# A change to a kernel

A Trainium2 kernel in raw Bass. Each change is traced through the code before it is run; then its result is given, and at the end why.

## The inputs

The reference program's inputs, by name, type and shape:

~~~text
L0_attn_x: float32 [8, 512, 128]
L0_attn_ln_g: float32 [128]
L0_attn_ln_b: float32 [128]
L0_attn_w_xproj: float32 [128, 192]
L0_attn_w_dt: float32 [64, 128]
L0_attn_b_dt: float32 [128]
L0_attn_A_log: float32 [128, 64]
L0_attn_D_ssm: float32 [128]
L0_attn_w_ssm_out: float32 [128, 128]
L0_attn_wq: float32 [128, 128]
L0_attn_wk: float32 [128, 32]
L0_attn_wv: float32 [128, 32]
L0_attn_wo: float32 [128, 128]
L0_attn_rel_bias: float32 [65, 16]
L0_attn_w_wm: float32 [128, 128]
L0_attn_b_wm: float32 [128]
L0_attn_episodic: float32 [1, 512, 16]
L0_attn_w_dc1: float32 [16, 64]
L0_attn_b_dc1: float32 [64]
L0_attn_w_dc2: float32 [64, 128]
L0_attn_b_dc2: float32 [128]
L0_attn_w_imp: float32 [128, 1]
L0_attn_b_imp: float32 [1]
L0_attn_w_conv: float32 [128, 4]
L0_attn_b_conv: float32 [128]
L0_ffn_kernel: float32 [128, 128]
L0_ffn_bias: float32 [128]
L0_ffn_a: float32 [128, 16]
L0_ffn_b: float32 [16, 128]
~~~

## The kernel

This version passes the check below. Parts that the changes do not touch are left out, as marked.

~~~python
from contextlib import ExitStack
import concourse.bass as bass
from concourse import mybir
F32 = mybir.dt.float32
BF16 = mybir.dt.bfloat16
ALU = mybir.AluOpType
ACT = mybir.ActivationFunctionType
AX = mybir.AxisListType
NB = 8
L = 512
D = 128
NT = L // 128
H, KVH, HD = 16, 4, 8
REP = H // KVH
W = 32
NBLK = L // W
HALO = W
LP = L + 2 * HALO
# ... lines 19 to 25 left out
MASKED = -1.0e9
BIG = 3.0e38
UNITS = D // 2
PAIRS = UNITS // 2
GROUPS = UNITS // 4
RW_ATTN, RW_SSM, RW_CONV, RW_MEM, MEM_MIX = 0.2, 0.45, 0.15, 0.2, 0.3
# ... lines 32 to 64 stand in the diff
    return SCORES_AT.get(s - lag)
def memory_tile_at(s, lag):
    fam, name = JOB_AT.get(s - lag, ("", ""))
    return int(name[2]) if name[:2] == "es" else None
LN = {n: i + 1 for i, n in enumerate(
    ["stats", "aggr", "ve", "nm", "r", "nb", "vr", "vrr", "ve2", "r2", "xa", "xn"])}
# ... lines 71 to 75 left out
N_PARTS_DMA = 9
SP = {n: i + 1 for i, n in enumerate(
    ["abs", "relu", "exp", "sum", "ln", "lost", "log1p", "dt", "u", "hi", "r", "mid", "lo"])}
N_SP = len(SP)
CV = {n: i + 1 for i, n in enumerate(["v", "tanh", "cs"])}
N_CV = len(CV)
# ... lines 82 to 89 stand in the diff
    ctx = ExitStack()
    with ctx:
        def sb(name, shape, dt=F32):
            return ctx.enter_context(nc.sbuf_tensor(name, shape, dt))
        def sem(name):
            return ctx.enter_context(nc.semaphore(name))
        bank = [ctx.enter_context(nc.psum_tensor(f"bank{i}", [128, 512], F32)) for i in range(8)]
        uP, yP, sP, ptP, jobP = bank[0:4], bank[4], bank[5], bank[6], bank[7]
        ident = sb("ident", [128, 128])
# ... lines 99 to 107 left out
        wq_s = sb("wq_s", [D, H * HD])
        wv_s = sb("wv_s", [D, KVH * HD])
        wk_s = sb("wk_s", [D, KVH * HD])
        wo_p = sb("wo_p", [128, REP, D])
# ... lines 112 to 153 left out
        xaT = [sb(f"xaT{p}", [D, LP]) for p in range(2)]
        xnT = sb("xnT", [D, L])
        B2 = [sb(f"B2_{p}", [128, L]) for p in range(2)]
        C2 = [sb(f"C2_{p}", [128, L]) for p in range(2)]
        sp_e, sp_r = (t[:, :, :].rearrange("p t d -> p (t d)") for t in (xn, xa))
# ... lines 159 to 165 stand in the diff
        dt_rows = nc.dram_tensor("dt_rows", [2, D, L], F32, kind="Internal").ap()
        decay = sb("decay", [128, POOL_Q, L])
# ... lines 168 to 175 stand in the diff
        hst = sb("hst", [128, 4, L])
        prod = sb("prod", [128, 8, L])
        yT = sb("yT", [D, L])
        s_sb = sb("s_sb", [128, 2, KVH, 3 * W])
        nmax = sb("nmax", [128, 2, KVH])
        prob = sb("prob", [128, 4, KVH, 3 * W])
        psum_r = sb("psum_r", [128, 4, KVH])
        pinv = sb("pinv", [128, 4, KVH])
        probT = sb("probT", [3 * W, KVH, 128])
        ao4 = sb("ao4", [128, REP, L])
# ... lines 186 to 190 left out
        mprobT = sb("mprobT", [128, 4, L])
        epiT, hidT, decT = mprobT[0:CD, 0, :], mprobT[0:64, 1, :], mprobT[:, 2, :]
        cv_v = sb("cv_v", [D, L])
        cv_a = sb("cv_a", [D, L])
        cs = sb("cs", [D, L])
        fT = sb("fT", [D, L])
# ... lines 197 to 204 left out
        zT, z = fT, outb
        x_in = [sem(f"x_in{i}") for i in range(2)]
        w_first, w_in = sem("w_first"), sem("w_in")
        a_in = sem("a_in")
        rel_out, bias_in = sem("rel_out"), sem("bias_in")
        bias_done = sem("bias_done")
        pool_zeros = sem("pool_zeros")
        w_scaled = sem("w_scaled")
        const_ready = sem("const_ready")
        pt_clean = sem("pt_clean")
        init = sem("init")
        u_ready = sem("u_ready")
        exp_done, dbx_done, scan_done = sem("exp_done"), sem("dbx_done"), sem("scan_done")
        prod_done, red_done, y_started, y_evac = sem("prod_done"), sem("red_done"), sem("y_started"), sem("y_evac")
        s_ready, s_max = sem("s_ready"), sem("s_max")
        p_exp, p_inv, p_norm = sem("p_exp"), sem("p_inv"), sem("p_norm")
        pt_ready, pt_evac, pv_ready, ao_evac = sem("pt_ready"), sem("pt_evac"), sem("pv_ready"), sem("ao_evac")
# ... lines 222 to 233 stand in the diff
        INDEX = {"p": PRE, "m": MEM, "t": TAIL}
        def wait(eng, s, value):
            if isinstance(value, int) and value <= 0:
                return
            eng.wait_ge(s, value)
        def job_count(fam, B, name):
            return B * COUNT[fam] + INDEX[fam][name] + 1
        def column(v):
            return v.rearrange("(p a) -> p a", a=1)
        def job_bank(front, name):
            return bank[4 + PRE[name] % 4] if front else jobP
        def wait_job(eng, fam, B, name):
            wait(eng, ready[fam], job_count(fam, B, name))
        def run_batches(eng, front, body, tail):
            front(0, 0)
            body(0, 0)
            with eng.Fori(0, (NB - 2) // 2) as k:
# ... lines 251 to 254 left out
        def first(B):
            return isinstance(B, int) and B == 0
        def last(B):
            return isinstance(B, int) and B == NB - 1
        INIT = {n: i + 1 for i, n in enumerate(
            ["A_t", "A_e", "A_n", "rel_t", "rel_c",
             "epi_t", "epi_c", "hid", "gelu", "dec", "dec_c", "dec_s", "dec_t", "dec_m",
# ... lines 262 to 279 stand in the diff
            return x_sb[:, bass.ds(B, 1), :, :].rearrange("p a t d -> p (a t) d")
        def softplus_step(eng, B, name):
            steps = {"log1p": (sp_l, sp_l, sp_t, ALU.subtract),
                     "dt": (dtv, sp_l, sp_r, ALU.add),
                     "u": (uv, dtv, xnT, ALU.mult)}
            o, a, b, op = steps[name]
            wait(eng, sp_step, B * N_SP + SP[name] - 1)
            eng.tensor_tensor(o[:, :], a[:, :], b[:, :], op).then_inc(sp_step, 1)
        def part_step(eng, B, name):
            wait(eng, sp_step, B * N_SP + SP[name] - 1)
            if name == "r":
                eng.tensor_tensor(res[:, :], uv[:, :], parts[:, 0, :], ALU.subtract).then_inc(sp_step, 1)
            else:
                eng.tensor_tensor(parts[:, 2, :], res[:, :], parts[:, 1, :], ALU.subtract).then_inc(sp_step, 1)
        def spread_parts(eng, B, p, part):
            wait(eng, sp_step, B * N_SP + SP[("hi", "mid", "lo")[part]])
            for c in range(POOL_Q):
                eng.dma_start(spread[p][32 * part:32 * part + 32, c, :],
                             parts[32 * c:32 * c + 32, part, :]).then_inc(parts_in, 16)
        block = ctx.enter_context(nc.Block())
        @block.sync
        def _(sp):
# ... lines 302 to 306 left out
            for dst, src in ((g_col, column(ln_g)), (b_col, column(ln_b)), (w_dti[:, :], w_xproj[:, 0:DTR]),
# ... lines 308 to 311 left out
                sp.dma_start(dst, src).then_inc(w_first, 16)
                n += 1
                if n == 2:
                    for j in range(2):
                        sp.dma_start(alog2[:, j, :], A_log).then_inc(a_in, 16)
            assert n == N_FIRST_DMA
            sp.dma_start(rel_raw[:, :], rel_bias).then_inc(a_in, 16)
            for b in range(1, NB):
                x_load(b)
            sp.wait_ge(init, INIT["rel_c"])
            sp.dma_start(rel_dram, relpad[:, :].unsqueeze(1).to_broadcast([H, W, RELPAD])).then_inc(rel_out, 16)
            sp.wait_ge(rel_out, 16)
            flat = rel_dram.rearrange("h q k -> (h q k)")
            for v in range(3):
                for r in range(REP):
                    src = bass.AP(flat.tensor, flat.offset + r * W * RELPAD + W,
                                  [[RELPAD - 1, W], [REP * W * RELPAD, KVH], [1, 3 * W]])
                    sp.dma_start(bias3[r * W:(r + 1) * W, v, :, :], src).then_inc(bias_in, 16)
            def store_rows(B, p):
                wait(sp, sp_step, B * N_SP + SP["u"])
                sp.dma_start(dt_rows[p], dtv[:, :]).then_inc(rows_out, 16)
                sp.dma_start(u_rows[p], uv[32 * POOL_Q:32 * POOL_Q + 32, :]).then_inc(urows_out, 16)
            def widen_u(B, p, m):
                wait(sp, scan_done, B * UNITS + 8 * (m - U_SLOTS) + 8)
                if m == 0:
                    wait(sp, urows_out, (B + 1) * 16)
                flat = u_rows.rearrange("a d t -> (a d t)")
                for j in range(2):
                    row = p * 32 + 4 * m + j
                    src = bass.AP(flat.tensor, flat.offset + row * L, [[0, 64], [2 * L, 2], [1, L]])
                    sp.dma_start(uwide[m % U_SLOTS][64 * j:64 * j + 64, :, :], src).then_inc(uwide_in[m % U_SLOTS], 16)
            def widen(B, p, m):
                wait(sp, exp_done, B * UNITS + 2 * (m - SLOTS) + 2)
                if m == 0:
                    wait(sp, rows_out, (B + 1) * 16)
                flat = dt_rows.rearrange("a d t -> (a d t)")
                for j in range(2):
                    row = p * D + 64 * (m % 2) + 2 * (m // 2) + j
                    src = bass.AP(flat.tensor, flat.offset + row * L, [[0, 64], [32 * L, 2], [1, L]])
                    sp.dma_start(wide[m % SLOTS][64 * j:64 * j + 64, :, :], src).then_inc(wide_in[m % SLOTS], 16)
            def body(B, p):
                for m in range(UNIT_PAIRS):
                    if m + SLOTS < UNIT_PAIRS:
                        widen(B, p, m + SLOTS)
                    elif not last(B):
                        widen(B + 1, 1 - p, m + SLOTS - UNIT_PAIRS)
                    if m % 4 == 3:
                        if m // 4 + U_SLOTS < GROUPS // 2:
                            widen_u(B, p, m // 4 + U_SLOTS)
                        elif not last(B):
# ... lines 362 to 378 stand in the diff
                                 (wconv_s[:, :], w_conv),
                                 (epi[:, :, :], episodic[0].rearrange("(c p) k -> p c k", p=128)),
                                 (w_dc1_s[:, :], w_dc1), (bdc1_col[:, :], column(b_dc1)), (w_dc2_s[:, :], w_dc2),
                                 (wf[:, :], ffn_w), (fa[:, :], ffn_a), (fb[:, :], ffn_b),
                                 (bias_row[:, :, :], ffn_bias.rearrange("(a b n) -> a b n", a=1, b=1).to_broadcast([1, NT, D])),
                                 (w_ssm[:, :], w_ssm_out), (w_x[:, :], w_wm)):
                    sp.dma_start(dst, src).then_inc(w_in, 16)
                    n += 1
                sp.wait_ge(const_ready, 2)
                for g in range(KVH):
                    sp.dma_start(wo_p[32 * g:32 * g + HD, :, :],
                                 wo[g * REP * HD:(g + 1) * REP * HD, :].rearrange("(r h) e -> h r e", r=REP)) \
# ... lines 391 to 422 stand in the diff
                sp.dma_start(dst.rearrange("(t p) d -> p t d", p=128), outb[:, :, :]).then_inc(out_done, 16)
            run_batches(sp, front, body, store)
            sp.wait_ge(out_done, 16 * NB + 1)
        @block.scalar
        def _(act):
# ... lines 428 to 434 left out
            nc.scalar.activation(A_rep[:, :], A_rep[:, :], ACT.Copy, scale=-1.0).then_inc(init, 1)
            act.wait_ge(init, INIT["rel_t"])
            act.wait_ge(const_ready, 1)
            nc.scalar.activation(relpad[:, W:W + 2 * W + 1], jobP[0:H, 0:2 * W + 1], ACT.Copy,
                                 scale=-1.0).then_inc(init, 1)
            def setup_step(s):
                if s == 0:
                    act.wait_ge(w_in, 16 * N_W_DMA)
                    act.wait_ge(init, INIT["epi_t"])
                    nc.scalar.activation(epiT, jobP[0:CD, :], ACT.Copy).then_inc(init, 1)
# ... lines 445 to 447 left out
                if s == 2:
# ... lines 449 to 451 left out
                    nc.scalar.activation(decTs[:, :], decT, ACT.Copy, scale=float(D) ** -0.5).then_inc(init, 1)
                if s == 3:
                    act.wait_ge(init, INIT["dec_t"])
                    nc.scalar.activation(dec_m[:, :, :].rearrange("p c d -> p (c d)"), jobP[:, :], ACT.Copy,
                                         scale=RW_MEM * MEM_MIX).then_inc(init, 1)
                    nc.scalar.activation(wf_abs[:, :], wf[:, :], ACT.Abs).then_inc(init, 1)
                if s == 5:
                    act.wait_ge(init, INIT["w_bc"])
                    nc.scalar.activation(wsc[:, 0:1], jobP[:, 0:1], ACT.Copy).then_inc(init, 1)
                if s == 6:
                    act.wait_ge(init, INIT["fa_t"])
                    nc.scalar.activation(faT[:, :], jobP[0:RANK, 0:D], ACT.Copy).then_inc(init, 1)
            def ln_apply(B):
                wait(act, ln_step, B * N_LN + LN["r2"])
                for t in range(NT):
                    ins = nc.scalar.activation(xa[:, t, :], xin(B)[:, t, :], ACT.Identity, bias=nb[:, t:t + 1],
                                               scale=rr[:, t:t + 1])
                ins.then_inc(ln_step, 1)
            def normalise2(B):
                wait(act, l2_step, B * N_L2 + L2["nb"])
                wait(act, out_done, B * 16 + 1)
                for t in range(NT):
                    ins = nc.scalar.activation(z[:, t, :], x1[:, t, :], ACT.Identity, bias=nbz[:, t:t + 1],
                                               scale=rz[:, t:t + 1])
                ins.then_inc(l2_step, 1)
            def scale_xn(B):
                wait(act, ln_step, B * N_LN + LN["xa"])
# ... lines 479 to 487 stand in the diff
                    ins = nc.scalar.activation(xnT[:, :], job[:, :], ACT.Identity, bias=b_col, scale=g_col)
                elif name == "dti":
                    ins = nc.scalar.activation(dti[:, :], job[0:DTR, :], ACT.Copy)
                elif name in "BC":
                    ins = nc.scalar.activation((B2 if name == "B" else C2)[p][:, :], job[:, :], ACT.Copy)
                elif name == "dtpre":
                    nc.scalar.activation(sp_e[:, :], job[:, :], ACT.Abs, bias=bdt_col).then_inc(sp_step, 1)
                    nc.scalar.activation(sp_r[:, :], job[:, :], ACT.Relu, bias=bdt_col).then_inc(sp_step, 1)
                    act.wait_ge(sp_step, B * N_SP + SP["relu"])
# ... lines 497 to 511 stand in the diff
                nc.scalar.activation(sp_e[:, :], sp_e[:, :], ACT.Exp, scale=-1.0).then_inc(sp_step, 1)
            def softplus_logs(B):
                wait(act, sp_step, B * N_SP + SP["sum"])
                nc.scalar.activation(sp_l[:, :], sp_e[:, :], ACT.Ln, bias=1.0).then_inc(sp_step, 1)
            def high_parts(B):
                wait(act, parts_in, B * 16 * N_PARTS_DMA)
                wait(act, sp_step, B * N_SP + SP["u"])
                nc.scalar.activation(parts[:, 0, :], uv[:, :], ACT.Copy).then_inc(sp_step, 1)
            def mid_parts(B):
                wait(act, sp_step, B * N_SP + SP["r"])
                nc.scalar.activation(parts[:, 1, :], res[:, :], ACT.Copy).then_inc(sp_step, 1)
            def front(B, p):
                ln_apply(B)
                scale_xn(B)
                for name in PRE:
                    if name == "B":
                        softplus_exp(B)
# ... lines 529 to 534 stand in the diff
                for part in (1, 2):
                    spread_parts(act, B, p, part)
                for s in range(AHEAD):
                    unit_exp(B, s)
            def unit_exp(B, s):
                i, q = divmod(s, 4)
# ... lines 541 to 546 left out
                nc.scalar.activation(to, wide[m % SLOTS][:, s % 2, :], ACT.Exp,
                                     scale=A_rep[:, g:g + 1]).then_inc(exp_done, 1)
            def y_copy(B):
                wait(act, red_done, (B + 1) * GROUPS)
                nc.scalar.activation(yT[:, :], yP[:, :], ACT.Copy).then_inc(y_evac, 1)
            def probabilities(B, k, half):
                if half == 0:
                    wait(act, s_max, B * NBLK + k + 1)
                    wait(act, pt_ready, B * NBLK + k - 3)
                for g in (2 * half, 2 * half + 1):
# ... lines 557 to 561 left out
            def probT_copy(B, k):
                wait(act, pt_ready, B * NBLK + k + 1)
                wait(act, pv_ready, B * NBLK + k)
                nc.scalar.activation(probT[:, :, :].rearrange("p g t -> p (g t)"), ptP[0:3 * W, :], ACT.Copy) \
                    .then_inc(pt_evac, 1)
            def ao_copy(B, k):
                wait(act, pv_ready, B * NBLK + k + 1)
                if k == 0:
                    wait(act, ready["t"], B * N_TAIL - N_TAIL + 1)
                nc.scalar.activation(ao4[:, :, k * W:(k + 1) * W],
                                     ptP[:, 0:128].rearrange("p (r q) -> p r q", r=REP), ACT.Copy).then_inc(ao_evac, 1)
            def mem_exp(B, t):
# ... lines 574 to 580 left out
                act.sem_inc(done["m"], 1)
            def mem_diag(B, t):
                wait(act, m_inv, B * NT + t + 1)
                nc.scalar.activation(mdiag[:, t % 2, :], ident[:, :], ACT.Copy, scale=minv[:, t:t + 1]).then_inc(m_diag, 1)
            def memT_copy(B, t):
# ... lines 586 to 588 left out
                nc.scalar.activation(mprobT[:, :, t * 128:(t + 1) * 128],
                                     jobP[:, :].rearrange("p (c t) -> p c t", c=4), ACT.Copy).then_inc(done["m"], 1)
            def conv_bias(B):
                wait_job(act, "m", B, "conv")
# ... lines 593 to 595 left out
            def conv_tanh(B):
                nc.scalar.activation(cv_a[:, :], cv_v[:, :], ACT.Tanh, scale=0.5).then_inc(cv_step, 1)
            def proj_copy(B):
                wait_job(act, "t", B, "proj")
                nc.scalar.activation(fT[:, :], jobP[:, :], ACT.Identity, bias=bwm_s[:, :]).then_inc(done["t"], 1)
            def zT_copy(B):
                wait_job(act, "t", B, "zT")
                nc.scalar.activation(zT[:, :], jobP[:, :], ACT.Copy).then_inc(done["t"], 1)
# ... lines 604 to 614 left out
            def body(B, p):
                for s in range(UNITS):
# ... lines 617 to 629 left out
                    for half in range(2):
                        k = block_at(s, EXP_LAG[half])
                        if k is not None:
                            probabilities(B, k, half)
# ... lines 634 to 639 left out
                    t = memory_tile_at(s, M_EXP_LAG)
                    if t is not None:
                        mem_exp(B, t)
                    t = memory_tile_at(s, M_DIAG_LAG)
                    if t is not None:
# ... lines 645 to 650 stand in the diff
                        if s == AT["ln_apply"]:
                            ln_apply(B + 1)
                        if s == AT["scale_xn"]:
                            scale_xn(B + 1)
                        if s == AT["softplus_exp"]:
                            softplus_exp(B + 1)
                        if s == AT["softplus_logs"]:
                            softplus_logs(B + 1)
                        if s == AT["high"]:
# ... lines 660 to 667 left out
            run_batches(act, front, body, tail)
        @block.tensor
        def _(pe):
            mm = nc.tensor.matmul
# ... lines 672 to 675 left out
            pe.wait_ge(const_ready, 1)
            pe.wait_ge(a_in, 16 * 3)
            nc.tensor.transpose(jobP[:, 0:D], alog2[:, :, :].rearrange("p j n -> p (j n)"), ident[:, :]).then_inc(init, 1)
            pe.wait_ge(init, INIT["A_n"])
            nc.tensor.transpose(jobP[0:H, 0:2 * W + 1], rel_raw[:, :], ident[0:2 * W + 1, 0:2 * W + 1]).then_inc(init, 1)
            pe.wait_ge(init, INIT["rel_c"])
            pe.wait_ge(w_first, 16 * N_FIRST_DMA)
            def setup_step(s):
                if s == 0:
                    pe.wait_ge(w_in, 16 * N_W_DMA)
                    wait(pe, done["p"], job_count("p", 0, "v"))
                    transposes([epi[:, c, :] for c in range(4)], CD, 128).then_inc(init, 1)
                if s == 1:
                    pe.wait_ge(init, INIT["epi_c"])
                    mm(jobP[0:64, :], w_dc1_s[:, :], epiT, start=True, stop=True).then_inc(init, 1)
                if s == 2:
                    pe.wait_ge(init, INIT["gelu"])
                    mm(jobP[:, :], w_dc2_s[:, :], hidT, start=True, stop=True).then_inc(init, 1)
# ... lines 694 to 696 left out
                if s == 4:
                    pe.wait_ge(init, INIT["w_max"])
                    nc.tensor.transpose(jobP[0:1, 0:D], wmax[:, :], ident[:, :]).then_inc(init, 1)
                if s == 5:
                    pe.wait_ge(init, INIT["w_max1"])
                    mm(jobP[:, 0:1], ones_row[:, :], wmax1[:, :], start=True, stop=True).then_inc(init, 1)
                if s == 6:
                    pe.wait_ge(init, INIT["w_q3"])
                    nc.tensor.transpose(jobP[0:RANK, 0:D], fa[:, :], ident[:, :]).then_inc(init, 1)
                if s == 7:
                    pe.wait_ge(init, INIT["fa_c"])
                    mm(jobP[:, 0:D], faT[:, :], fb[:, :], start=True, stop=True).then_inc(init, 1)
# ... lines 709 to 712 left out
            def fill(fam, B, name):
                if before[0] is not None:
                    f, b, n = before[0]
                    wait(pe, done[f], job_count(f, b, n))
            def filled(ins, fam, B, name):
                ins.then_inc(ready[fam], 1)
                before[0] = (fam, B, name)
            def pre_job(name, B, p, front=False):
                job = job_bank(front, name)
                if not front:
                    fill("p", B, name)
                elif PRE[name] >= 4:
                    pe.wait_ge(done["p"], PRE[name] - 3)
                if name == "xaT":
                    wait(pe, ln_step, B * N_LN + LN["xa"])
                    ins = transposes([xa[:, t, :] for t in range(NT)], 128, 128, job)
                elif name == "xnT":
                    wait(pe, ln_step, B * N_LN + LN["xn"])
                    ins = transposes([xn[:, t, :] for t in range(NT)], 128, 128, job)
                elif name == "dti":
                    wait(pe, done["p"], job_count("p", B, "xnT"))
                    ins = mm(job[0:DTR, :], w_dti[:, :], xnT[:, :], start=True, stop=True)
                elif name == "dtpre":
                    wait(pe, done["p"], job_count("p", B, "dti"))
                    ins = mm(job[:, :], w_dt_s[:, :], dti[:, :], start=True, stop=True)
                elif name in "BC":
# ... lines 739 to 749 stand in the diff
            def unit_u(B, p, s):
                i, q = divmod(s, 4)
                if q == POOL_Q:
                    return
                if s == 0:
                    wait(pe, parts_in, (B + 1) * 16 * N_PARTS_DMA)
                wait(pe, scan_done, B * UNITS + s - 3)
                mm(uP[q][:, :], sel_bc[:, i, :, :].rearrange("k j n -> k (j n)"), spread[p][:, q, :],
                   start=True, stop=True).then_inc(u_ready, 1)
            def front(B, p):
                for name in PRE:
# ... lines 761 to 766 stand in the diff
            def y_start(B, p):
                if first(B):
                    pe.wait_ge(w_scaled, 1)
                wait(pe, y_evac, B)
                mm(yP[:, :], ddiag[:, :], xaT[p][:, HALO:HALO + L], start=True, stop=False,
                   skip_group_check=True).then_inc(y_started, 1)
            def reduce_group(B, i):
                wait(pe, prod_done, B * PAIRS + 2 * i + 2)
                for q in range(4):
                    ins = mm(yP[32 * q:32 * q + 32, :], sel_red[:, i, :], prod[:, (i % 2) * 4 + q, :], start=False,
                             stop=(i == GROUPS - 1), skip_group_check=True)
# ... lines 778 to 785 stand in the diff
            def prob_transposes(B, k):
                wait(pe, p_norm, B * NBLK + k + 1)
                wait(pe, ao_evac, B * NBLK + k)
                for g in range(KVH):
                    ins = nc.tensor.transpose(ptP[0:3 * W, g * 128:(g + 1) * 128], prob[:, k % 4, g, :], ident[:, :])
# ... lines 791 to 797 stand in the diff
                ins.then_inc(pv_ready, 1)
            def conv_tap(B, p, tap):
                if tap == 0:
                    fill("m", B, "conv")
                o = HALO - (TAPS - 1) + tap
                ins = mm(jobP[:, :], convdiag[:, tap, :], xaT[p][:, o:o + L], start=(tap == 0), stop=(tap == TAPS - 1))
                if tap == TAPS - 1:
                    filled(ins, "m", B, "conv")
            def mem_job(name, B, p):
                fill("m", B, name)
                if name[:2] == "es":
                    t = int(name[2])
                    ins = mm(jobP[:, :], xaT[p][:, HALO + t * 128:HALO + (t + 1) * 128], decTs[:, :], start=True,
                             stop=True)
                else:
                    t = int(name[2])
                    wait(pe, m_diag, B * NT + t + 1)
                    for c in range(4):
                        ins = mm(jobP[:, c * 128:(c + 1) * 128], mprob[:, t % 2, c * 128:(c + 1) * 128],
                                 mdiag[:, t % 2, :], start=True, stop=True)
                filled(ins, "m", B, name)
            def project(B, p, n):
# ... lines 820 to 826 left out
                elif n < 6:
                    wait(pe, done["m"], job_count("m", B, "pt3"))
                    ins = mm(jobP[:, :], dec_m[:, n - 2, :], mprobT[:, n - 2, :], start=False, stop=False)
                elif n < 10:
                    wait(pe, ao_evac, (B + 1) * NBLK)
# ... lines 832 to 846 left out
            def tail_job(name, B, p):
                if name != "ffn":
                    fill("t", B, name)
                if name == "back":
                    wait(pe, done["t"], job_count("t", B, "proj"))
# ... lines 852 to 858 left out
            def body(B, p):
                before[0] = ("p", B, "v")
                for s in range(UNITS):
# ... lines 862 to 888 left out
                    fam, name = JOB_AT.get(s, ("", ""))
# ... lines 890 to 893 left out
                    if fam == "p" and not last(B):
                        pre_job(name, B + 1, 1 - p)
                    if fam == "m" and name != "conv":
                        mem_job(name, B, p)
                    if last(B) and 0 < s - JOB_SLOT["pt3"] <= N_EARLY:
                        project(B, p, s - JOB_SLOT["pt3"] - 1)
            def tail(B, p):
# ... lines 901 to 904 left out
                tail_job("back", B, p)
                tail_job("zT", B, p)
                ffn_begin(B)
                tail_job("ffn", B, p)
            run_batches(pe, front, body, tail)
        @block.vector
        def _(dve):
            v = nc.vector
            dve.sem_inc(out_done, 1)
            def skip_diagonal():
# ... lines 915 to 920 stand in the diff
                v.memset(bias3[:, 2, :, 2 * W:3 * W], -MASKED).then_inc(bias_done, 1)
                dve.wait_ge(bias_done, 1)
            def setup_step(s):
                if s == 1:
                    dve.wait_ge(w_in, 16 * N_W_DMA)
                    v.tensor_scalar(wo_p[:, :, :], wo_p[:, :, :], RW_ATTN, None, ALU.mult)
                    v.tensor_scalar(w_ssm[:, :], w_ssm[:, :], RW_SSM, None, ALU.mult)
                    v.scalar_tensor_tensor(w_x[:, :], w_x[:, :], RW_MEM, ident[:, :], ALU.mult, ALU.add)
                    v.tensor_scalar(cs_id[:, :], ident[:, :], 0.5 * RW_CONV, None, ALU.mult)
                    v.tensor_scalar(bwm_s[:, :], bwm_col, RW_MEM, None, ALU.mult)
                    for k in range(TAPS):
                        ins = v.tensor_scalar(convdiag[:, k, :], ident[:, :], wconv_s[:, k:k + 1], None, ALU.mult)
                    ins.then_inc(w_scaled, 1)
                if s == 3:
                    dve.wait_ge(init, INIT["w_abs"])
                    v.tensor_reduce(wmax[:, :], wf_abs[:, :], AX.X, ALU.max).then_inc(init, 1)
                if s == 4:
                    dve.wait_ge(init, INIT["w_maxt"])
                    v.tensor_reduce(wmax1[:, :], jobP[0:1, 0:D], AX.X, ALU.max).then_inc(init, 1)
                if s == 5:
# ... lines 941 to 944 left out
                    v.tensor_scalar(wsc[:, 2:3], wsc[:, 0:1], 1.0 / 7.0, None, ALU.mult).then_inc(init, 1)
                    dve.wait_ge(init, INIT["w_s"])
                    v.tensor_scalar(wf_abs[:, :], wf[:, :], wsc[:, 1:2], ROUND, ALU.mult, ALU.add).then_inc(init, 1)
# ... lines 948 to 950 left out
                    v.tensor_scalar(wf_abs[:, :], wf_abs[:, :], -8.0, wsc[:, 2:3], ALU.max, ALU.mult).then_inc(init, 1)
                if s == 7:
                    dve.wait_ge(init, INIT["ab"])
                    v.tensor_tensor(W2[:, :], wf_abs[:, :], jobP[:, 0:D], ALU.add).then_inc(init, 1)
            def ln_stats(B):
# ... lines 956 to 963 left out
            def ln_aggr(B):
# ... lines 965 to 967 left out
            def softplus_sum(B):
                dve.wait_ge(sp_step, B * N_SP + SP["exp"])
                v.tensor_scalar(sp_t[:, :], sp_e[:, :], 1.0, None, ALU.add).then_inc(sp_step, 1)
# ... lines 971 to 974 left out
            def front(B, p):
# ... lines 976 to 987 left out
            def unit_input(B, p, s):
                if s == 0:
                    wait(dve, done["p"], job_count("p", B, "C"))
# ... lines 991 to 994 left out
                v.tensor_tensor(uP[s % 4][:, :], uP[s % 4][:, :], B2[p][:, :], ALU.mult).then_inc(dbx_done, 1)
            def unit_scan(B, s):
# ... lines 997 to 1005 left out
                v.tensor_tensor_scan(hst[:, s % 4, :], kept, into[:, :], 0.0, ALU.mult,
                                     ALU.add).then_inc(scan_done, 1)
            def scores_there(B, k):
                wait(dve, s_ready, B * NBLK + k + 1)
                wait(dve, p_exp, B * NBLK + k - 1)
# ... lines 1011 to 1017 left out
            def inverse_sums(B, k):
                wait(dve, p_exp, B * NBLK + k + 1)
                wait(dve, p_norm, B * NBLK + k - 3)
                v.reciprocal(pinv[:, k % 4, :], psum_r[:, k % 4, :]).then_inc(p_inv, 1)
            def mem_max(B, t):
                wait_job(dve, "m", B, f"es{t}")
                v.tensor_reduce(mmx[:, t:t + 1], jobP[:, :], AX.X, ALU.max, negate=True).then_inc(m_max, 1)
# ... lines 1025 to 1027 left out
            def conv_gate(B):
                wait(dve, cv_step, B * N_CV + CV["tanh"])
                wait(dve, ready["t"], B * N_TAIL - N_TAIL + 1)
                v.scalar_tensor_tensor(cs[:, :], jobP[:, :], bconv_col, cv_a[:, :], ALU.add, ALU.mult).then_inc(cv_step, 1)
                wait(dve, cv_step, B * N_CV + CV["cs"])
                dve.sem_inc(done["m"], 1)
            def residual(B):
                wait_job(dve, "t", B, "back")
# ... lines 1036 to 1038 left out
                dve.sem_inc(done["t"], 1)
# ... lines 1040 to 1048 left out
            def output(B):
                wait_job(dve, "t", B, "ffn")
# ... lines 1051 to 1053 left out
                dve.sem_inc(done["t"], 1)
# ... lines 1055 to 1104 left out
            run_batches(dve, front, body, tail)
        @block.gpsimd
        def _(pool):
# ... lines 1108 to 1112 left out
            g.memset(ident[:, :], 0.0).then_inc(pool_zeros, 1)
            pool.wait_ge(pool_zeros, 1)
            g.affine_select(out=ident[:, :], in_=ident[:, :], compare_op=ALU.not_equal, fill=1.0, base=0,
                            pattern=[[-1, 128]], channel_multiplier=1).then_inc(const_ready, 1)
            def other_constants():
                g.memset(wo_p[:, :, :], 0.0).then_inc(const_ready, 1)
                g.memset(k4[:, :, :], 0.0)
                for p in range(2):
                    g.memset(xaT[p][:, 0:HALO], 0.0)
# ... lines 1122 to 1129 stand in the diff
                for part in range(3):
                    rows = sel_bc[32 * part:32 * part + 32, :, :, :]
                    g.affine_select(out=rows, in_=rows, compare_op=ALU.not_equal, fill=1.0, base=0,
                                    pattern=[[-2, GROUPS], [-1, 2], [0, NS]], channel_multiplier=1) \
                        .then_inc(pool_zeros, 1)
# ... lines 1135 to 1144 left out
                ins.then_inc(const_ready, 1)
            def ln_root_step(B, n):
                o, a, b, op = ((ve, mv[:, :, 1], eps_t, ALU.add), (nm, mv[:, :, 0], mone, ALU.mult),
                               (rr, ve[:, :], mhalf, ALU.pow), (nb, nm[:, :], rr, ALU.mult),
                               (vr, mv[:, :, 1], rr, ALU.mult), (vr, vr[:, :], rr, ALU.mult),
                               (vr, vr[:, :], eps_t, ALU.add), (rr2, vr[:, :], mhalf, ALU.pow))[n]
                wait(pool, ln_step, B * N_LN + LN["aggr"] + n)
                g.tensor_tensor(o[:, :], a, b[:, :], op).then_inc(ln_step, 1)
            def front(B, p):
# ... lines 1154 to 1161 stand in the diff
                if m % 2 == 0:
                    wait(pool, red_done, B * GROUPS + m // 2 - 1)
                g.tensor_tensor(prod[:, 2 * (m % 4):2 * (m % 4) + 2, :], hst[:, 2 * (m % 2):2 * (m % 2) + 2, :],
                                C2[p][:, :].unsqueeze(1).to_broadcast([128, 2, L]), ALU.mult).then_inc(prod_done, 1)
            def prob_norm(B, k):
                wait(pool, p_inv, B * NBLK + k + 1)
                g.tensor_tensor(prob[:, k % 4, :, :], prob[:, k % 4, :, :],
                                pinv[:, k % 4, :].unsqueeze(2).to_broadcast([128, KVH, 3 * W]), ALU.mult) \
                    .then_inc(p_norm, 1)
            def pool_input(B, p, i):
                if i == 0:
                    wait(pool, done["p"], job_count("p", B, "B"))
# ... lines 1174 to 1176 left out
                g.tensor_tensor(u, u, B2[p][:, :], ALU.mult).then_inc(gbx_done, 1)
            def root2(B):
                for n, (o, a, b, op) in enumerate(((vz, mv2[:, :, 1], eps_t, ALU.add), (nmz, mv2[:, :, 0], mone, ALU.mult),
                                                   (rz, vz[:, :], mhalf, ALU.pow), (nbz, nmz[:, :], rz, ALU.mult))):
# ... lines 1181 to 1231 left out
~~~

## The check

Each version is built for the chip and then run in the instruction-level simulator with its race detector on. The run must end, and the outputs must be finite and agree with the reference within bounds. A version can fail by a data race, a semaphore race, a deadlock, NaN or inf, wrong values, a read of memory that it has not written, or a refusal by the build. The simulator fills memory that was never written with NaN and refuses most reads of bytes that still belong to an earlier tile. The race detector takes semaphore waits and drains, with what follows from them, as order. Queue order serves between TensorE's matmuls and transposes, except in the row-tile case below; on another engine it does not order a compute instruction's write after an earlier compute instruction's read, whatever the distance. It also counts as data races, when nothing orders them, two engines on one PSUM bank and 32-partition quadrant, reads included; two matmuls from different row tiles of one tiling mode into one bank and quadrant; and two Pool instructions in which different Q7 cores both read or both write the same 16 partitions, the cores being counted from each operand's start partition. A wait on an engine's compute instruction covers its earlier compute instructions. Most reads of SBUF or PSUM bytes last written under another tensor's name are refused, padding included.

## Change 1, to the kernel above

~~~diff
--- before.py
+++ after.py
@@ -32,33 +32,29 @@
 ROUND = 12582912.0
 RELPAD = 160
 PRE = {n: i for i, n in enumerate(["xaT", "xnT", "dti", "dtpre", "B", "C", "q", "k", "v"])}
-MEM = {n: i for i, n in enumerate(["es0", "conv", "es1", "pt0", "es2", "pt1", "es3", "pt2", "pt3"])}
+MEM = {n: i for i, n in enumerate(["es0", "pt0", "conv", "es1", "es2", "pt1", "es3", "pt2", "pt3"])}
 TAIL = {n: i for i, n in enumerate(["proj", "back", "zT", "ffn"])}
 N_PRE, N_MEM, N_TAIL = len(PRE), len(MEM), len(TAIL)
-JOB_AT = {12: ("t", "back"), 14: ("p", "xaT"), 15: ("p", "xnT"), 22: ("t", "zT"), 25: ("t", "ffn"),
-          27: ("p", "dti"), 28: ("p", "dtpre"), 29: ("p", "B"), 30: ("p", "C"), 31: ("m", "es0"),
-          37: ("m", "conv"), 39: ("m", "es1"), 42: ("m", "pt0"), 44: ("m", "es2"), 47: ("m", "pt1"),
-          49: ("m", "es3"), 52: ("p", "q"), 53: ("m", "pt2"), 54: ("p", "k"), 56: ("m", "pt3"),
-          63: ("p", "v")}
+JOB_AT = {12: ("t", "back"), 14: ("p", "xaT"), 15: ("p", "xnT"), 16: ("m", "es0"), 22: ("t", "zT"),
+          25: ("t", "ffn"), 27: ("m", "pt0"), 28: ("p", "dti"), 29: ("p", "dtpre"), 30: ("p", "B"), 31: ("p", "C"),
+          36: ("m", "conv"), 38: ("m", "es1"), 42: ("m", "es2"), 46: ("m", "pt1"), 47: ("m", "es3"),
+          51: ("m", "pt2"), 52: ("p", "q"), 54: ("p", "k"), 56: ("m", "pt3"), 62: ("p", "v")}
 EMPTY_LAG = 0
 N_EARLY = 6
 JOB_SLOT = {name: s for s, (_, name) in JOB_AT.items()}
 AT = {
     "reduce": 3, "y_copy": 2, "project": 0, "proj_copy": 11, "residual": 13, "aggr2": 15, "root2": 16,
     "normalise2": 21, "ffn": 24, "output": 26,
-    "ln_stats": 0, "ln_aggr": 2, "ln_root": 4, "ln_apply": 11, "scale_xn": 12, "softplus_exp": 28, "sum": 31,
-    "softplus_logs": 30, "rounding": 32, "log1p": 31, "dt": 31, "u": 33, "high": 36, "r": 38,
+    "ln_stats": 0, "ln_aggr": 2, "ln_root": 4, "ln_apply": 11, "scale_xn": 12, "softplus_exp": 29, "sum": 30,
+    "softplus_logs": 30, "rounding": 32, "log1p": 32, "dt": 32, "u": 33, "high": 36, "r": 38,
     "mid": 42, "lo": 44,
-    "y_start": 5, "tanh": 37, "gate": 38,
+    "y_start": 5, "tanh": 36, "gate": 37,
 }
 SETUP_AT = 5
 ROWS_AT = {"store": 10, "rows": 18}
 PART_DMA_AT = {19: 0, 22: 1, 24: 2}
-HEAD_DMA_AT = {27: 0, 28: 1, 29: 2, 30: 3}
-KEY_DMA_AT = 31
-VALUE_DMA_AT = {0: (0, 1, 2), 1: (3, 4, 5), 2: (6, 7, 8), 3: (9, 10, 11)}
-M_MAX_LAG, M_EXP_LAG, M_INV_LAG, M_DIAG_LAG = 1, 2, 4, 5
-SCORES_AT = {3 + 33 * k // 10: k for k in range(NBLK)}
+M_MAX_LAG, M_EXP_LAG, M_INV_LAG, M_DIAG_LAG = 2, 3, 4, 5
+SCORES_AT = {33 * k // 10: k for k in range(NBLK)}
 BIAS_LAG, EXP_LAG, INV_LAG, NORM_LAG, PT_LAG, PT_COPY_LAG, PV_LAG, AO_COPY_LAG = 2, (3, 4), 6, 5, 9, 9, 11, 11
 AHEAD = 2
 def block_at(s, lag):
@@ -82,8 +78,6 @@
 L2 = {n: i + 1 for i, n in enumerate(["x1", "stats", "aggr", "ve", "nm", "r", "nb", "z"])}
 N_L2 = len(L2)
 N_PROJ = 3 + 4 + REP
-N_Q_DMA = KVH * REP
-N_V_DMA = 12
 def hybrid_block_kernel(nc, x, ln_g, ln_b, w_xproj, w_dt, b_dt, A_log, D_ssm, w_ssm_out, wq, wk, wv,
                         wo, rel_bias, w_wm, b_wm, episodic, w_dc1, b_dc1, w_dc2, b_dc2, w_conv,
                         b_conv, ffn_w, ffn_bias, ffn_a, ffn_b, rel_dram, out):
@@ -159,7 +153,6 @@
         sp_l = sb("sp_l", [D, L])
         sp_t = sb("sp_t", [D, L])
         uv = sb("uv", [D, L])
-        kn = uv[0:KVH * HD, :]
         dti, dtv, res = sp_l[0:DTR, :], sp_t, sp_r
         parts = sb("parts", [D, 3, L], BF16)
         spread = [sb(f"spread{p}", [96, POOL_Q, L], BF16) for p in range(2)]
@@ -168,8 +161,8 @@
         wide = [sb(f"wide{c}", [128, 2, L]) for c in range(SLOTS)]
         u_rows = nc.dram_tensor("u_rows", [2, 32, L], F32, kind="Internal").ap()
         uwide = [sb(f"uwide{c}", [128, 2, L]) for c in range(U_SLOTS)]
-        qn = sb("qn", [H * HD, L])
-        v_tok = sb("v_tok", [128, NT, KVH, HD])
+        q_mask = sb("q_mask", [128, REP])
+        wk_rep = sb("wk_rep", [D, 128])
         q4 = sb("q4", [128, NBLK, REP, W])
         k4 = sb("k4", [128, KVH, LP])
         vw = sb("vw", [3 * W, NBLK, KVH, HD])
@@ -222,12 +215,12 @@
         ready = {f: sem(f"{f}_job_ready") for f in "pmt"}
         done = {f: sem(f"{f}_job_done") for f in "pmt"}
         ln_step, sp_step, cv_step, l2_step = sem("ln_step"), sem("sp_step"), sem("cv_step"), sem("l2_step")
-        parts_in, k_in, v_in = sem("parts_in"), sem("k_in"), sem("v_in")
+        parts_in = sem("parts_in")
         rows_out = sem("rows_out")
         wide_in = [sem(f"wide_in{c}") for c in range(SLOTS)]
         urows_out, gbx_done = sem("urows_out"), sem("gbx_done")
         uwide_in = [sem(f"uwide_in{c}") for c in range(U_SLOTS)]
-        q0_in, q_in = sem("q0_in"), sem("q_in")
+        head_tables = sem("head_tables")
         m_max, m_exp, m_inv, m_diag = sem("m_max"), sem("m_exp"), sem("m_inv"), sem("m_diag")
         out_ready, out_done = sem("out_ready"), sem("out_done")
         COUNT = {"p": N_PRE, "m": N_MEM, "t": N_TAIL}
@@ -262,18 +255,6 @@
              "w_abs", "w_max", "w_maxt", "w_max1", "w_bc", "w_c", "w_r", "w_s", "w_q1", "w_q2", "w_q3",
              "fa_t", "fa_c", "ab", "W2"])}
         N_FIRST_DMA, N_W_DMA = 13, 18
-        def spread_heads(eng, B, g):
-            wait(eng, done["p"], job_count("p", B, "q"))
-            for r in range(REP):
-                h = g * REP + r
-                eng.dma_start(q4[32 * g:32 * g + HD, :, r, :],
-                              qn[h * HD:(h + 1) * HD, :].rearrange("p (n q) -> p n q", q=W)) \
-                    .then_inc(q0_in if first(B) else q_in, 16)
-        def wait_heads(eng, B):
-            if first(B):
-                eng.wait_ge(q0_in, 16 * N_Q_DMA)
-            else:
-                wait(eng, q_in, B * 16 * N_Q_DMA)
         def xin(B):
             if isinstance(B, int):
                 return x_sb[:, B, :, :]
@@ -362,17 +343,11 @@
                             widen_u(B + 1, 1 - p, m // 4 + U_SLOTS - GROUPS // 2)
                     if m == ROWS_AT["store"] and not first(B):
                         store(B - 1, 1 - p)
-                    if m in VALUE_DMA_AT and not first(B):
-                        window_values(B, VALUE_DMA_AT[m])
                     if not last(B):
                         if m == ROWS_AT["rows"]:
                             store_rows(B + 1, 1 - p)
                         if m in PART_DMA_AT:
                             spread_parts(sp, B + 1, 1 - p, PART_DMA_AT[m])
-                        if m in HEAD_DMA_AT:
-                            spread_heads(sp, B + 1, HEAD_DMA_AT[m])
-                        if m == KEY_DMA_AT:
-                            keys(B + 1)
             def load_weights():
                 n = 0
                 for dst, src in ((bconv_col, column(b_conv)), (bwm_col, column(b_wm)), (bdc2_col, column(b_dc2)),
@@ -391,32 +366,15 @@
                         .then_inc(w_in, 16)
                     n += 1
                 assert n == N_W_DMA
-            def keys(B):
-                wait(sp, done["p"], job_count("p", B, "k"))
-                for g in range(KVH):
-                    sp.dma_start(k4[32 * g:32 * g + HD, g, HALO:HALO + L], kn[g * HD:(g + 1) * HD, :]) \
-                        .then_inc(k_in, 16)
-            def window_values(B, which):
-                wait(sp, done["p"], job_count("p", B, "v"))
-                for j, m in (divmod(n, 4) for n in which):
-                    blocks = [n for n in range(NBLK) if 0 <= n - 1 + j < NBLK and (n - 1 + j) % 4 == m]
-                    t0 = (blocks[0] - 1 + j) // 4
-                    sp.dma_start(vw[32 * j:32 * j + 32, blocks[0]:blocks[-1] + 1:4, :, :]
-                                 .rearrange("p n g h -> p n (g h)"),
-                                 v_tok[32 * m:32 * m + 32, t0:t0 + len(blocks), :, :]
-                                 .rearrange("p t g h -> p t (g h)")).then_inc(v_in, 16)
             def front(B, p):
                 store_rows(B, p)
                 spread_parts(sp, B, p, 0)
                 widen(B, p, 0)
-                keys(B)
                 for m in range(1, SLOTS):
                     widen(B, p, m)
                 for m in range(U_SLOTS):
                     widen_u(B, p, m)
                 load_weights()
-                for at in VALUE_DMA_AT.values():
-                    window_values(B, at)
             def store(B, p):
                 wait(sp, out_ready, B + 1)
                 dst = out[B] if isinstance(B, int) else out[bass.ds(B, 1)].rearrange("a l d -> (a l) d")
@@ -479,9 +437,25 @@
                 for t in range(NT):
                     ins = nc.scalar.activation(xn[:, t, :], xa[:, t, :], ACT.Copy, scale=rr2[:, t:t + 1])
                 ins.then_inc(ln_step, 1)
+            def query_copies(half, job):
+                for r in (2 * half, 2 * half + 1):
+                    ins = nc.scalar.activation(q4[:, :, r, :], job[:, :].rearrange("p (n q) -> p n q", q=W), ACT.Copy,
+                                               scale=q_mask[:, r:r + 1])
+                return ins
+            def key_copies(half, job):
+                for g in (2 * half, 2 * half + 1):
+                    ins = nc.scalar.activation(k4[32 * g:32 * g + 32, g, HALO:HALO + L], job[32 * g:32 * g + 32, :],
+                                               ACT.Copy)
+                return ins
+            def second_half(name, B):
+                copies = query_copies if name == "q" else key_copies
+                copies(1, jobP).then_inc(done["p"], 1)
             def pre_job(name, B, p, front=False):
                 job = job_bank(front, name)
                 wait_job(act, "p", B, name)
+                if name in "qk" and not front:
+                    (query_copies if name == "q" else key_copies)(0, job)
+                    return
                 if name == "xaT":
                     ins = nc.scalar.activation(xaT[p][:, HALO:HALO + L], job[:, :], ACT.Copy)
                 elif name == "xnT":
@@ -497,15 +471,13 @@
                     act.sem_inc(done["p"], 1)
                     return
                 elif name == "k":
-                    ins = nc.scalar.activation(kn, job[0:KVH * HD, :], ACT.Copy)
+                    for half in range(2):
+                        ins = key_copies(half, job)
                 elif name == "v":
-                    wait(act, v_in, B * 16 * N_V_DMA)
-                    ins = nc.scalar.activation(v_tok[:, :, :, :].rearrange("p t g h -> p (t g) h"),
-                                               job[:, 0:128].rearrange("p (a h) -> p a h", h=HD), ACT.Copy)
+                    ins = nc.scalar.activation(vw[:, :, :, :].rearrange("p n g h -> p (n g h)"), job[0:3 * W, :], ACT.Copy)
                 else:
-                    if not first(B):
-                        wait_heads(act, B - 1)
-                    ins = nc.scalar.activation(qn[:, :], job[:, :], ACT.Copy, scale=-float(HD) ** -0.5)
+                    for half in range(2):
+                        ins = query_copies(half, job)
                 ins.then_inc(done["p"], 1)
             def softplus_exp(B):
                 wait(act, sp_step, B * N_SP + SP["relu"])
@@ -529,6 +501,8 @@
                         softplus_logs(B)
                     if name == "q":
                         high_parts(B)
+                        act.wait_ge(const_ready, 3)
+                        act.wait_ge(head_tables, 3)
                     if name == "k":
                         mid_parts(B)
                     pre_job(name, B, p, front=True)
@@ -645,6 +619,9 @@
                         mem_diag(B, t)
                     if s - EMPTY_LAG in JOB_AT:
                         empty_job(*JOB_AT[s - EMPTY_LAG], B, p)
+                    fam, name = JOB_AT.get(s - 1, ("", ""))
+                    if fam == "p" and name in "qk" and not last(B):
+                        second_half(name, B + 1)
                     if s == AT["tanh"]:
                         conv_tanh(B)
                     if not last(B):
@@ -739,11 +716,11 @@
                     w = w_B2 if name == "B" else w_C2
                     ins = mm(job[:, :], w[:, :, :].rearrange("d j n -> d (j n)"), xnT[:, :], start=True, stop=True)
                 elif name == "k":
-                    ins = mm(job[0:KVH * HD, :], wk_s[:, :], xaT[p][:, HALO:HALO + L], start=True, stop=True)
+                    ins = mm(job[:, :], wk_rep[:, :], xaT[p][:, HALO:HALO + L], start=True, stop=True)
                 elif name == "v":
-                    for t in range(NT):
-                        ins = mm(job[:, t * 32:(t + 1) * 32], xaT[p][:, HALO + t * 128:HALO + (t + 1) * 128],
-                                 wv_s[:, :], start=True, stop=True)
+                    for n in range(NBLK):
+                        ins = mm(job[0:3 * W, n * 32:(n + 1) * 32], xaT[p][:, n * W:n * W + 3 * W], wv_s[:, :],
+                                 start=True, stop=True)
                 else:
                     ins = mm(job[:, :], wq_s[:, :], xaT[p][:, HALO:HALO + L], start=True, stop=True)
                 filled(ins, "p", B, name)
@@ -761,6 +738,7 @@
                     if name == "q":
                         pe.wait_ge(const_ready, 3)
                         pe.wait_ge(pt_clean, 1)
+                        pe.wait_ge(head_tables, 2)
                     pre_job(name, B, p, front=True)
                 for s in range(AHEAD):
                     unit_u(B, p, s)
@@ -778,8 +756,7 @@
                 ins.then_inc(red_done, 1)
             def scores(B, p, k):
                 if k == 0:
-                    wait(pe, k_in, (B + 1) * 16 * KVH)
-                    wait_heads(pe, B)
+                    wait(pe, done["p"], job_count("p", B, "k"))
                 wait(pe, s_max, B * NBLK + k)
                 mm(sP[:, 0:KVH * 3 * W], q4[:, k, :, :].rearrange("p r q -> p (r q)"), k4[:, :, k * W:k * W + 3 * W],
                    start=True, stop=True).then_inc(s_ready, 1)
@@ -791,7 +768,7 @@
                 ins.then_inc(pt_ready, 1)
             def values(B, p, k):
                 if k == 0:
-                    wait(pe, v_in, (B + 1) * 16 * N_V_DMA)
+                    wait(pe, done["p"], job_count("p", B, "v"))
                 wait(pe, pt_evac, B * NBLK + k + 1)
                 for g in range(KVH):
                     ins = mm(ptP[32 * g:32 * g + HD, 0:128], vw[:, k, g, :], probT[:, g, :], start=True, stop=True)
@@ -915,6 +892,13 @@
                 dve.wait_ge(const_ready, 1)
                 dve.wait_ge(w_first, 16 * N_FIRST_DMA)
                 v.tensor_scalar(ddiag[:, :], ident[:, :], dssm_col, None, ALU.mult).then_inc(w_scaled, 1)
+                v.tensor_reduce(q_mask[:, :], ident[:, :].rearrange("p (g r h) -> p r g h", g=KVH, r=REP), AX.XY,
+                                ALU.add).then_inc(head_tables, 1)
+                v.tensor_scalar(wk_rep[:, :].rearrange("p (g r h) -> p g r h", g=KVH, r=REP),
+                                wk_s[:, :].rearrange("p (g h) -> p g h", g=KVH).unsqueeze(2)
+                                .to_broadcast([D, KVH, REP, HD]), 1.0, None, ALU.mult).then_inc(head_tables, 1)
+                dve.wait_ge(head_tables, 1)
+                v.tensor_scalar(q_mask[:, :], q_mask[:, :], -float(HD) ** -0.5, None, ALU.mult).then_inc(head_tables, 1)
             def finish_bias():
                 dve.wait_ge(bias_in, 16 * 3 * REP)
                 v.memset(bias3[:, 0, :, 0:W], -MASKED)
@@ -1122,8 +1106,6 @@
                     g.memset(xaT[p][:, HALO + L:LP], 0.0)
                 g.memset(sel_bc[:, :, :, :], 0.0)
                 g.memset(sel_red[:, :, :], 0.0)
-                g.memset(q4[:, :, :, :], 0.0)
-                g.memset(vw[:, :, :, :], 0.0)
                 g.memset(ones_row[:, :], 1.0).then_inc(pool_zeros, 1)
                 turn = 2
                 pool.wait_ge(pool_zeros, turn)
@@ -1154,8 +1136,7 @@
                 for n in range(8):
                     ln_root_step(B, n)
                 other_constants()
-                for i in range(KVH):
-                    spread_heads(pool, B, i)
+                pool.wait_ge(const_ready, 3)
                 pool_input(B, p, 0)
             def pair_product(B, p, m):
                 wait(pool, scan_done, B * UNITS + 2 * m + 2)
~~~

### Trace

1. Hunks in order.
- `MEM`, `JOB_AT`, `AT`, memory lags and `SCORES_AT` are re-timed; all body jobs share `jobP` (bank 7).
- `N_Q_DMA`, `N_V_DMA`, `kn`, `qn`, `v_tok`, `k_in`, `v_in`, `q0_in`, `q_in` go; `q_mask`, `wk_rep`, `head_tables` come.
- `spread_heads`, `wait_heads`, `keys`, `window_values` and their calls go.
- ACT: `query_copies`, `key_copies`, `second_half` write `q4`, `k4` from PSUM; "v" writes `vw` directly; front waits added.
- PE: "k" uses `wk_rep`; "v" is 16 matmuls; `scores`, `values` wait on `done["p"]`.
- DVE builds `q_mask`, `wk_rep`.
- Pool: memsets of `q4`, `vw` go; `const_ready` 3 is waited for.

2. Job chain on `jobP`. "m" jobs by slot: 16 es0, 27 pt0, 36 conv, 38 es1, 42 es2, 46 pt1, 47 es3, 51 pt2, 56 pt3, which is the new `MEM` order. "p": 14, 15, 28, 29, 30, 31, 52, 54, 62, the `PRE` order. `fill` waits for the previous job's `done`. es0 at 16 follows xnT (emptied at 15), has max at 18, exp at 19, done before zT at 22. es3 at 47: exp at 50, pt2 at 51. es1 at 38: exp at 41, es2 at 42. Each release stands at an earlier slot than the next fill.

3. Memory buffers `mprob[:, t % 2]`, `mdiag[:, t % 2]`. Diags fall at 21, 43, 47, 52; pt at 27, 46, 51, 56, each later. Does exp es2 (45) overwrite slot 0 under pt0 (27)? es2 ready lies later on PE, and a wait on it covers pt0. exp es3 (50) follows pt1 (46) likewise, since es3 is issued at 47. `memT_copy` pt0 at 27 writes `mprobT`, read by `project` of B-1; pt0 ready follows those matmuls on PE. In batch 0 es0 reads `decTs` at 16 and pt0 overwrites the `epiT`/`hidT`/`decT` views; the placing of `setup_step` (`SETUP_AT = 5`, eight steps printed) is in left-out lines. With one step per slot the printed ones end at 12.

4. Softplus chain for B+1. dtpre at 29, `softplus_exp` at 29 comes after `empty_job` in the ACT body. DVE "sum" at 30 waits for exp. ACT at 30 empties "B", then `softplus_logs` waits for `SP["sum"]`, issued by DVE at 30. Does DVE at 30 need ACT past that point? Block 9 is scored at 29, its DVE step is at 31; `inverse_sums` at 29 (block 7, scored at 23) needs exps at 26, 27. `unit_exp` runs `AHEAD` 2. "sum" moved from 31 to 30, which only shortens the old dependency. rounding 32, log1p and dt 32 on Pool, u 33 are ordered by `sp_step` counts. No cycle appears.

5. `SCORES_AT`: k=0→0, 1→3, 9→29, 15→49. PV and copy of block 15 at 60. `done["p"]` increments per batch: in the body q and k now increment only in `second_half` (53, 55), one each, so `N_PRE` = 9 holds. PE k at 54 waits for q done at 53; pt3 at 56 waits for k done at 55. For the last batch `pre_job` on PE and `second_half` are both skipped; `empty_job` is left out.

6. Overwrite of `q4` at 52 after `scores(B,15)` reads it at 49? ACT runs `wait_job(act, "p", B+1, "q")`; that matmul is issued after slot 49 on PE, and the Trainium skill, "TensorE: Matmul & The Clock Gate", states that matmuls finish in program order. The second half at 53 follows on ACT behind the same wait. `k4` at 54, 55 is covered alike. `vw` at 62 is last read by `values(B,15)` at 60, before the v matmuls at 62. The removed waits `v_in`, `wait_heads` are replaced by this order. Readers: `scores` waits for count B*9+8 (k), which covers the q copies; `values` waits for B*9+9.

7. `name in "qk"`: with an empty name it is true, but `fam == "p"` guards it in the body; no other `PRE` name is a substring of "qk".

8. Front, batch 0. Banks: q index 6 → bank 6, k → bank 7, v index 8 → bank 4. Waits `done["p"] >= PRE-3` are unchanged. `head_tables`: DVE increments 1, 2, 3 in strict FIFO. PE waits for 2 before q, covering `wk_rep`. ACT waits for 3 and `const_ready` 3, covering `q_mask` and the `k4` memset, as the third increment ends `other_constants`. DVE waits for 1 before scaling `q_mask`; could two increments meet it? Both come from DVE's own queue in order, so the first reaches 1. The call site of `skip_diagonal` is left out; it also raises `w_scaled` 1. Its waits are `const_ready` 1 and `w_first`. `wk_s` is not in the printed `load_weights` list, and `keys` was formerly reached before `load_weights`, so it belongs to `w_first`.

9. Pool's new `wait_ge(const_ready, 3)` waits for its own last increment, issued just before; it ends. Pool reaches `other_constants` after `ln_root_step`, which needs DVE statistics only.

10. Coverage. `q4[:, :, r, :]` is written on 128 partitions for r = 0..3: whole tensor. `vw` is 96 × 512, written whole from `job[0:96, :]`; PE fills columns n*32..n*32+32 for n = 0..15, up to 512. `xaT` slice for n=15: 480..576 = LP. Halos are zeroed by Pool and PE waits `const_ready` 3 at q. Rows 0..95 are tokens (n-1)W..(n+2)W, with zeros at the edges, as before. All 16 matmuls have `start=True`; the Trainium skill, "PSUM — Partial Sum Buffer", says this clears bits, not data, and nothing accumulates here. All use K=128, one row tile.

11. Values of scores. Partition p = 32g + 8r + h holds q head g*4+r, dim h. `q_mask[p, r]` sums `ident[p, (g r h)]` over g, h: 1 where p's r matches, then times −HD^-0.5. `wk_rep[d, (g r h)] = wk[d, (g h)]`, so job row 32g+8r+h is k of group g, dim h. `k4[32g:32g+32, g]` receives it; other quadrants of column g stay zero. Score [(r,q),(g,t)] = sum over h of scale·q[g*4+r, h]·k[g, h], identical to the old layout with the same sign.

12. Legality. `key_copies` starts at partitions 0, 32, 64, 96 with 32 partitions on both sides. The scale is a [128,1] SBUF pointer on `ACT.Copy`, a form also used by `mem_diag`; fp32 on both sides. The DVE reduce has a 4-D input and reduces XY to [128,4]; the `tensor_scalar` has a zero step on a source only. Space: `qn` and `v_tok` (2.5 KiB) leave, about 0.5 KiB comes. The Trainium skill does not say more on zero-step DVE sources.

13. Conv. conv at 36 follows C at 31; tanh 36 is after `empty_job` on ACT, gate 37 releases `done["m"]`, es1 fills at 38. Offsets match the old 37/37/38/39. `ptP` traffic keeps its lags, shifted by three; block 0 transposes at 9, after the previous batch's copy at 60, ordered by `ao_evac`.

14. No printed line gives a fault. The riskiest new access is ACT's write of `vw` and `q4` over the previous batch's operands, closed by `wait_job(act, "p", B, name)`. Remaining risk lies in left-out lines: setup placement before es0 at 16, `finish_bias` before the DVE bias step now at slot 2, and order inside slots. The forecast is a pass.

Verdict before the run: it passes the check (chance of passing: 66 in 100).

### Result

The version passed the check.

## Why change 1 passed

A near version failed with a data race:

~~~text
RaceCondition: Serialization hazard (Pool instruction with Q7 core 0 reading SBUF partitions 64-79 then Pool instruction with Q7 core 4 reading SBUF partitions 64-79): the earlier instruction is Pool instruction #33 and engine Pool is only synchronized with Pool instructions through #32 when the current instruction issues; two Q7 cores both reading, or both writing, the same 16 SBUF partitions at the same time can corrupt data and hang the Pool engine (seen on trn2 hardware). Make the Pool engine wait for the earlier instruction's completion before it issues the current one.
Earlier instruction:
[cut]
~~~

From that version to this one:

~~~diff
--- before.py
+++ after.py
@@ -1137,4 +1137,5 @@
                     ln_root_step(B, n)
                 other_constants()
+                pool.wait_ge(const_ready, 3)
                 pool_input(B, p, 0)
             def pair_product(B, p, m):
~~~

The tightest place is the Pool front, where the change removes the `spread_heads(pool, B, i)` loop. Each `spread_heads` began with `wait(eng, done["p"], job_count("p", B, "q"))`. The q matmul waits on `pe.wait_ge(const_ready, 3)`, so Pool issued `pool_input` only after `other_constants` had completed.

The line `pool.wait_ge(const_ready, 3)` restores this. The third increment is `ins.then_inc(const_ready, 1)` at the end of `other_constants`, and by the check's rules a wait on it covers Pool's earlier instructions.

The near version lacks only that line. Its message gives the deciding rule: two Q7 cores both reading, or both writing, the same 16 partitions need a completion wait. Pool was synchronized through #32 only, and #33 read partitions 64-79 with core 0.

Cores count from the operand's start partition, so #33 likely has an operand starting at 64 near the end of `other_constants`; `rows = sel_bc[32 * part:32 * part + 32, :, :, :]` with part 2 has that form, but the left-out lines 1135 to 1144 follow it and may hold #33 instead. Core 4 fits an operand starting at 0, likely in `g.tensor_tensor(u, u, B2[p][:, :], ALU.mult)`. The message is cut before the pair is named.

The Trainium skill, "GPSIMD Engine Reference", states that consecutive Pool instructions are no barrier between cores. The hazard is real on trn2; no chip run of either version is shown.

The trace in hindsight. The trace reached the pass without the deciding cause. Step 9 checked `wait_ge(const_ready, 3)` only for ending ("it ends") and never asked what it orders; the `done["p"]` wait lost with Pool's `spread_heads` loop was not listed. Step 14 ranked the ACT writes of `vw` and `q4` riskiest; step 6 closed those correctly.

Step 13, "Offsets match the old 37/37/38/39": conv, tanh, gate, es1 at 36/36/37/38 do match.

Steps 3, 4, 5 and 8 rested on left-out lines: setup placement, slot order, `empty_job`, `wk_s` under `w_first`. The pass settles these and the `finish_bias` doubt for the simulator only.

To carry over. When a change removes a block from the Pool stream, list the waits it carried and what they covered through other engines. Then check the Pool instructions that become neighbours: where both read, or both write, the same 16 partitions from different start partitions, a wait that covers the earlier one's completion or an explicit drain is needed.
